# A change to a kernel

A Trainium2 kernel in Tile for eight cores. Each change is traced through the code before it is run; then its result is given, and at the end why.

## The inputs

From the reference program:

~~~python
kernel_name = 'mk_metaformer_d1_conv_nchw2048_r4_c02cf1'
_drawn_inputs = setup_float32
def setup_float32(seed: int=0):
    np.random.seed(seed)
    _w = jnp.asarray
    def _rec_inputs():
        import jax
        import jax.numpy as jnp
        _gk = jax.random.key(0)
        x = -0.0002221 + 1 * jax.random.normal(jax.random.fold_in(_gk, 1), (16, 512, 24, 8), jnp.float32)
        return x
    x = _rec_inputs()
    def _L0_conv_setup():
        import jax, jax.numpy as jnp
        from jax import lax
        import numpy as np
        B, C, H, W = (16, 512, 24, 8)
        CR = C // 8
        key = jax.random.key(0)
        k1, k2, k3, k4 = jax.random.split(key, 4)
        x = jax.random.normal(k1, (B, C, H, W), dtype=jnp.float32)
        fc1_w = jax.random.normal(k2, (CR, C), dtype=jnp.float32) * (1.0 / np.sqrt(C))
        fc2_w = jax.random.normal(k3, (C, CR), dtype=jnp.float32) * (1.0 / np.sqrt(CR))
        sa_w = jax.random.normal(k4, (1, 2, 7, 7), dtype=jnp.float32) * 0.1
        return {'x': x, 'fc1_w': fc1_w, 'fc2_w': fc2_w, 'sa_w': sa_w}
    _L0_conv_all = _L0_conv_setup()
    _L0_conv_in = {k: v for k, v in _L0_conv_all.items() if k in ('fc1_w', 'fc2_w', 'sa_w')}
    del _L0_conv_all
    def _L0_ffn_setup():
        import jax, jax.numpy as jnp
        import numpy as np
        EPS = 1e-05
        def _bitlinear(x, w):
            rms = jax.lax.rsqrt(jnp.maximum(jnp.mean(w * w), EPS))
            w_quant = jnp.clip(jnp.round(w * rms), -1.0, 1.0) / rms
            w_quant = jax.lax.stop_gradient(w_quant - w) + w
            scale = 127.0 / jnp.maximum(jnp.max(jnp.abs(x), axis=-1, keepdims=True), EPS)
            x_quant = jnp.clip(jnp.round(x * scale), -128.0, 127.0) / scale
            x_quant = jax.lax.stop_gradient(x_quant - x) + x
            return jnp.einsum('bsd,fd->bsf', x_quant, w_quant)
        key = jax.random.key(0)
        k1, k2, k3 = jax.random.split(key, 3)
        n_embd, d_ff = (512, 2048)
        B, S = (4, 512)
        x = jax.random.normal(k1, (B, S, n_embd), dtype=jnp.float32)
        w1 = jax.random.normal(k2, (d_ff, n_embd), dtype=jnp.float32) * 0.02
        w2 = jax.random.normal(k3, (n_embd, d_ff), dtype=jnp.float32) * 0.02
        return {'x': x, 'w1': w1, 'w2': w2}
    _L0_ffn_all = _L0_ffn_setup()
    _L0_ffn_in = {k: v for k, v in _L0_ffn_all.items() if k in ('w1', 'w2')}
    del _L0_ffn_all
    return {'x': x, 'L0_conv_fc1_w': _L0_conv_in['fc1_w'], 'L0_conv_fc2_w': _L0_conv_in['fc2_w'], 'L0_conv_sa_w': _L0_conv_in['sa_w'], 'L0_ffn_w1': _L0_ffn_in['w1'], 'L0_ffn_w2': _L0_ffn_in['w2']}
def setup_float32(seed=0):
    import zlib
    import numpy as np
    out = dict(_drawn_inputs(seed))
    spreads = {}
    factors = {}
    for name, (base, spread) in spreads.items():
        noise = np.random.default_rng([zlib.crc32(name.encode()), seed]).standard_normal(out[name].shape)
        drawn = base * np.exp(spread * noise) if base else spread * noise
        out[name] = jnp.asarray(drawn.astype(out[name].dtype))
    for name, factor in factors.items():
        out[name] = (out[name] * factor).astype(out[name].dtype)
    return out
def setup_inputs():
    return {k: jnp.asarray(v).astype(jnp.bfloat16) for k, v in setup_float32(0).items()}
~~~

## The kernel

This version passes the check below.

~~~python
import concourse.bass as bass
from concourse import mybir
from concourse.libnrt import (
    PhysicalAddress,
    get_dma_mask_from_physical,
    logical_to_physical_core_id,
)
from concourse.masks import make_identity
F32 = mybir.dt.float32
BF = mybir.dt.bfloat16
FP16 = mybir.dt.float16
ALU = mybir.AluOpType
ACT = mybir.ActivationFunctionType
AX = mybir.AxisListType
MAGIC = 1536.0
MESH = ("core_a", "core_b", "hbm")
PIECES = {0: [(0, 0, 128), (1, 0, 64)], 1: [(1, 64, 128), (2, 0, 128)]}
def input_shard_spec():
    return {
        "x": (MESH, None, None, None),
        "L0_ffn_w1": (MESH, None),
        "L0_ffn_w2": (None, MESH),
    }
def kernel(tc, ins, outs):
    nc = tc.nc
    x, fc1, fc2, saw = ins["x"], ins["L0_conv_fc1_w"], ins["L0_conv_fc2_w"], ins["L0_conv_sa_w"]
    w1, w2 = ins["L0_ffn_w1"], ins["L0_ffn_w2"]
    out = outs[0]
    V, S, T, G, SY = nc.vector, nc.scalar, nc.tensor, nc.gpsimd, nc.sync
    ET = mybir.EngineType
    with (
        tc.sbuf_pool(name="const", bufs=1) as cp,
        tc.tile_pool(name="dram", bufs=1, space=bass.MemoryType.DRAM) as dp,
        tc.psum_pool(name="ps", bufs=1) as pp,
    ):
        def psA(shape, dt, name):
            return pp.tile(shape, dt, tag="A", bufs=4, name=name)
        def psT(shape, dt, name):
            return pp.tile(shape, dt, tag="T", bufs=2, name=name)
        def psM(shape, dt, name):
            return pp.tile(shape, dt, tag="M", bufs=2, name=name)
        def sb(shape, dt, name):
            return cp.tile(shape, dt, name=name, tag=name, bufs=1)
        sumall = [sb([1, 8, 2], F32, f"sumall{k}") for k in range(2)]
        w1all = [sb([128, 8, 4, 128], BF, f"w1all{i}") for i in range(2)]
        w2all = sb([128, 8, 2, 512], BF, "w2all")
        gath = [sb([128, 8, 384], BF, f"gath{k}") for k in range(4)]
        xs = sb([128, 2, 4, 192], BF, "xs")
        xv = x.rearrange("b (p j) h w -> p b j (h w)", j=4)
        w1r = sb([128, 2, 512], BF, "w1r")
        w2r = sb([128, 4, 256], BF, "w2r")
        fc1r = sb([64, 512], BF, "fc1r")
        fc2r = sb([128, 4, 64], BF, "fc2r")
        pad = sb([94, 15], BF, "pad")
        SY.dma_start(out=xs[:, 0], in_=xv[:, 0])
        SY.dma_start(out=xs[:, 1], in_=xv[:, 1])
        SY.dma_start(out=w1r[:], in_=w1.rearrange("(i p) c -> p i c", i=2))
        SY.dma_start(out=fc1r[:], in_=fc1[:, :])
        SY.dma_start(out=fc2r[:], in_=fc2.rearrange("(p j) r -> p j r", j=4))
        cc_cm = tc.collective(
            replica_groups=[list(range(8))],
            shared_outs=[*[t[:] for t in sumall], *[t[:] for t in w1all], w2all[:], *[g[:] for g in gath]], sems=9)
        cc = cc_cm.__enter__()
        ms_cm = tc.manual_schedule(engines={ET.PE, ET.DVE, ET.Activation, ET.Pool})
        ms_cm.__enter__()
        V.memset(pad[:], 0.0)
        for ch in range(2):
            (S if ch else SY).dma_start(out=pad[ch * 47 + 20:ch * 47 + 27, 4:11], in_=saw[0, ch])
        warm = sb([128, 1], F32, "warm")
        V.memset(warm[:], 0.0)
        S.activation(warm[:], warm[:], ACT.Gelu)
        idb = sb([128, 128], BF, "idb")
        make_identity(nc, idb[:])
        ones = sb([128, 128], F32, "ones")
        V.memset(ones[:], 1.0)
        nhalf = sb([128, 1], F32, "nhalf")
        V.memset(nhalf[:], -0.5)
        phalf = sb([128, 1], F32, "phalf")
        V.memset(phalf[:], 0.5)
        idh = sb([128, 128], FP16, "idh")
        make_identity(nc, idh[:])
        rev = sb([96, 96], BF, "rev")
        G.memset(rev[:], 0.0)
        G.affine_select(out=rev[:], in_=rev[:], compare_op=ALU.not_equal, fill=1.0,
                        base=-95, pattern=[[1, 96]], channel_multiplier=1)
        sel = sb([128, 3, 2], BF, "sel")
        V.memset(sel[:], 0.0)
        V.memset(sel[:, 0, 0:1], 1.0)
        V.memset(sel[0:64, 1, 0:1], 1.0)
        V.memset(sel[64:128, 1, 1:2], 1.0)
        V.memset(sel[:, 2, 1:2], 1.0)
        NP = 47 * 15
        pd = dp.tile([94, 15], BF, name="pd")
        S.dma_start(out=pd[:], in_=pad[:])
        S.dma_start(out=w2r[:], in_=w2.rearrange("(p j) f -> p j f", j=4))
        traw = []
        for hf in range(2):
            t = sb([96, 2, 360], BF, f"thalf{hf}")
            for ch in range(2):
                src = pd[0:1, 0:1]
                src = bass.AP(tensor=src.tensor, offset=src.offset + ch * NP + hf * 12 * 15,
                              ap=[[15, 12], [1, 8], [1, 353]])
                SY.dma_start(out=t[:, ch, 0:353], in_=src)
            traw.append(t)
        xt = [sb([128, 512], BF, f"xt{c}") for c in range(3)]
        xn = [sb([128, 512], BF, f"xn{c}") for c in range(3)]
        px, stt, mv, rs1 = {}, {}, {}, {}
        pT = [pp.tile([128, 2, 384], BF, tag="A", bufs=4, name=f"xnT{h}") for h in range(2)]
        def x_transposes(c, psl, v):
            if c not in px:
                px[c] = psT([128, 512], BF, "xp")
            for j in range(4):
                T.transpose(px[c][psl, j * 128:(j + 1) * 128], v[:, j, :], idb[:])
        def ln1_bn(c):
            st = stt[c] = sb([128, 6], F32, f"st{c}")
            V.bn_stats(st[:], px[c][:])
            S.copy(xt[c][:], px[c][:])
        def ln1_stats(c):
            st = stt[c]
            m = mv[c] = sb([128, 2], F32, f"mv{c}")
            V.bn_aggr(m[:], st[:])
            V.tensor_scalar(out=m[:, 1:2], in0=m[:, 1:2], scalar1=1e-6, scalar2=None, op0=ALU.add)
            rs1[c] = sb([128, 1], F32, f"rs{c}")
            G.tensor_tensor(out=rs1[c][:], in0=m[:, 1:2], in1=nhalf[:], op=ALU.pow)
        def ln1_apply(c):
            V.tensor_scalar(out=xn[c][:], in0=xt[c][:], scalar1=mv[c][:, 0:1], scalar2=rs1[c][:],
                            op0=ALU.subtract, op1=ALU.mult)
        def ln1_transposes(c):
            for j in range(4):
                T.transpose(pT[j // 2][:, j % 2, c * 128:(c + 1) * 128], xn[c][:, j * 128:(j + 1) * 128], idb[:])
        ssum = sb([128, 2], F32, "ssum")
        mysum = sb([1, 2, 2], F32, "mysum")
        grams = {}
        def gram(blocks, k):
            pm = grams[k] = psM([128, 128], F32, "pm_gram")
            for n, blk in enumerate(blocks):
                T.matmul(pm[:], lhsT=blk, rhs=blk, start=(n == 0), stop=(n == len(blocks) - 1))
        def trace(k):
            junk = sb([128, 128], F32, f"gjunk{k}")
            V.tensor_tensor_reduce(out=junk[:], in0=grams[k][:], in1=idb[:], scale=1.0, scalar=0.0,
                                   op0=ALU.mult, op1=ALU.add, accum_out=ssum[:, k:k + 1])
        def send_sum(k):
            pm = psM([1, 2], F32, "pm_sum")
            for n in range(2):
                T.matmul(pm[:, n:n + 1], lhsT=ones[:, 0:1], rhs=ssum[:, k:k + 1], start=True, stop=True)
            return pm
        def send_sum2(k, pm):
            V.tensor_copy(mysum[:, k, :], pm[:])
            inc = cc.remote_dma_broadcast_einops(sumall[k][:], mysum[:, k, :], remote_sem=cc.sems[k],
                                                 repeat="R p f -> S p R f")
            cc.wait_inc(cc.sems[k], inc, acquire=[sumall[k][:]])
        th = [sb([128, 1], F32, f"th{k}") for k in range(2)]
        def threshold(k):
            pm = psM([128, 16], F32, "pm_bc")
            T.matmul(pm[:], lhsT=ones[0:1, :], rhs=sumall[k][:].rearrange("o r k -> o (r k)"), start=True, stop=True)
            return pm
        def threshold2(k, pm):
            gg = sb([128, 1], F32, f"gg{k}")
            V.tensor_reduce(gg[:], pm[:], axis=AX.X, op=ALU.add)
            V.tensor_scalar(out=gg[:], in0=gg[:], scalar1=0.125 / (2048 * 512), scalar2=0.25e-5, op0=ALU.mult, op1=ALU.max)
            G.tensor_tensor(out=th[k][:], in0=gg[:], in1=phalf[:], op=ALU.pow)
        def ternary(k, wt, allt, sem, name):
            sh = [128, 4, wt.shape[-1]] if k == 0 else list(wt.shape)
            pos = sb(sh, BF, f"wpos{name}")
            neg = sb(sh, BF, f"wneg{name}")
            q = sb(sh, BF, f"wq{name}")
            V.tensor_scalar(out=pos[:], in0=wt, scalar1=th[k][:], scalar2=None, op0=ALU.is_gt)
            V.tensor_scalar(out=neg[:], in0=wt, scalar1=-1.0, scalar2=th[k][:], op0=ALU.mult, op1=ALU.is_gt)
            V.tensor_tensor(out=q[:], in0=pos[:], in1=neg[:], op=ALU.subtract)
            fl = allt[:].rearrange("p r a b -> p r (a b)")
            inc = cc.remote_dma_broadcast_einops(fl, q[:].rearrange("p a b -> p (a b)"),
                                                 remote_sem=sem, repeat="R p f -> S p R f")
            cc.wait_inc(sem, inc, acquire=[allt[:]])
        thalf = []
        def conv_compact():
            for hf in range(2):
                tcmp = sb([96, 2, 24, 8], BF, f"tcmp{hf}")
                G.tensor_copy(tcmp[:], traw[hf][:].rearrange("p c (h w) -> p c h w", w=15)[:, :, :, 0:8])
                thalf.append(tcmp[:].rearrange("p c h w -> p c (h w)"))
        tz = {}
        TZ = {"A": (0, 0, 0, 128, 0), "B": (0, 0, 128, 64, 0), "C": (1, 64, 0, 64, 64), "D": (1, 0, 64, 128, 64)}
        for name in "ABCD":
            tz[name] = sb([128, 2, 256], BF, f"tz{name}")
            V.memset(tz[name][:, :, 192 * (1 - TZ[name][0]):192 * (1 - TZ[name][0]) + 64], 0.0)
        def toeplitz(name):
            b, prow, t0, nt, c0 = TZ[name]
            pt = psT([128, 2, 192], BF, "tzp")
            for ch in range(2):
                for hf in range(2):
                    T.matmul(
                        pt[prow:prow + nt, ch, 96 * (1 - hf):96 * (1 - hf) + 96],
                        lhsT=thalf[hf][:, ch, t0:t0 + nt], rhs=rev[:], is_transpose=True)
            S.copy(tz[name][prow:prow + nt, :, c0:c0 + 192], pt[prow:prow + nt, :, :])
        x1 = [sb([128, 512], BF, f"x1_{c}") for c in range(3)]
        xsum = [sb([128, 1], F32, f"xsum{c}") for c in range(3)]
        yy = [sb([128, 512], BF, f"yy_{c}") for c in range(3)]
        xnT = sb([128, 4, 384], BF, "xnT")
        pool = [sb([128, 4, 2], BF, f"pool{b}") for b in range(2)]
        hs = [sb([64, 1], BF, f"hs{b}") for b in range(2)]
        tca = [sb([128, 512], BF, f"tca{b}") for b in range(2)]
        cak2 = [sb([128, 4], BF, f"cak2{b}") for b in range(2)]
        ssb = [sb([128, 2, 2], BF, f"ssb{b}") for b in range(2)]
        tg = [sb([128, 2], F32, f"tg{b}") for b in range(2)]
        pca = {}
        def at_avg(b):
            pv = psM([128, 4], F32, "pm_avg")
            cs = [c for c, _, _ in PIECES[b]]
            for j in range(4):
                for n, c in enumerate(cs):
                    T.matmul(pv[:, j:j + 1], lhsT=xn[c][:, j * 128:(j + 1) * 128], rhs=sel[:, c, b:b + 1],
                             start=(n == 0), stop=(n == len(cs) - 1))
            S.mul(pool[b][:, :, 0], pv[:], 1.0 / 192.0)
        def at_xnT(b):
            bs = slice(b * 192, (b + 1) * 192)
            for h in range(2):
                S.copy(xnT[:, 2 * h:2 * h + 2, bs], pT[h][:, :, bs])
        fold = sb([128, 4, 168], BF, "fold")
        def at_max_fold(b, step):
            o = b * 192
            if step == 0:
                V.tensor_tensor(out=fold[:, :, 0:96], in0=xnT[:, :, o:o + 96], in1=xnT[:, :, o + 96:o + 192], op=ALU.max)
            elif step == 1:
                V.tensor_tensor(out=fold[:, :, 96:144], in0=fold[:, :, 0:48], in1=fold[:, :, 48:96], op=ALU.max)
            elif step == 2:
                V.tensor_tensor(out=fold[:, :, 144:168], in0=fold[:, :, 96:120], in1=fold[:, :, 120:144], op=ALU.max)
            else:
                V.tensor_reduce(pool[b][:, :, 1], fold[:, :, 144:168], axis=AX.X, op=ALU.max)
        def at_max(b, h):
            bs = slice(b * 192, (b + 1) * 192)
            V.tensor_reduce(pool[b][:, 2 * h:2 * h + 2, 1], pT[h][:, :, bs], axis=AX.X, op=ALU.max)
        def at_fc1(b):
            ph = psM([64, 2], F32, "pm_h")
            for j in range(4):
                T.matmul(ph[:], lhsT=fc1T[:, j, :], rhs=pool[b][:, j, :], start=(j == 0), stop=(j == 3))
            return ph
        def at_relu(b, ph):
            hr = sb([64, 2], F32, f"hr{b}")
            V.tensor_scalar(out=hr[:], in0=ph[:], scalar1=0.0, scalar2=0.0, op0=ALU.max, op1=ALU.add, accum_out=hs[b][:])
        def at_fc2(b):
            pc = pca[b] = psA([128, 512], F32, "pca")
            T.matmul(pc[:], lhsT=hs[b][:].to_broadcast([64, 128]), rhs=fc2T[:], start=True, stop=True)
            pk = psM([128, 4], F32, "pm_col")
            for j in range(4):
                T.matmul(pk[:, j:j + 1], lhsT=fc2T[:, j * 128:(j + 1) * 128], rhs=hs[b][:], start=True, stop=True)
            S.activation(tca[b][:], pc[:], ACT.Tanh, scale=0.5)
            cak = sb([128, 4], F32, f"cak{b}")
            S.activation(cak[:], pk[:], ACT.Tanh, scale=0.5)
            return cak
        def at_gain(b, cak):
            V.tensor_scalar(out=tca[b][:], in0=tca[b][:], scalar1=1.0, scalar2=None, op0=ALU.add)
            V.tensor_scalar(out=cak2[b][:], in0=cak[:], scalar1=0.5 / 512, scalar2=0.5 / 512, op0=ALU.mult, op1=ALU.add)
        def at_mean(b):
            psv = psM([128, 2], F32, "pm_sv")
            if b == 0:
                cols = [(0, 0, 128), (1, 128, 192)]
            else:
                cols = [(0, 128, 256), (1, 256, 384)]
            for n, k0, k1_ in cols:
                for j in range(4):
                    T.matmul(psv[0:k1_ - k0, n:n + 1], lhsT=xnT[:, j, k0:k1_], rhs=cak2[b][:, j:j + 1], start=(j == 0), stop=(j == 3))
            for n, k0, k1_ in cols:
                S.copy(ssb[b][0:k1_ - k0, 0, n:n + 1], psv[0:k1_ - k0, n:n + 1])
        def at_y(b):
            for n, (c, p0, p1) in enumerate(PIECES[b]):
                V.tensor_tensor_reduce(out=yy[c][p0:p1, :], in0=tca[b][p0:p1, :], in1=xn[c][p0:p1, :], scale=0.5,
                                       scalar=-3.0e38, op0=ALU.mult, op1=ALU.max,
                                       accum_out=ssb[b][p0:p1, 1, n:n + 1])
        def at_conv(b):
            pg = psM([128, 2], F32, "pm_g")
            for n in range(2):
                k = 0
                for ch in range(2):
                    for pn, (tn, (c, p0, p1)) in enumerate(zip("AB" if b == 0 else "CD", PIECES[b])):
                        T.matmul(pg[:, n:n + 1], lhsT=tz[tn][p0:p1, ch, n * 128:(n + 1) * 128],
                                 rhs=ssb[b][p0:p1, ch, pn:pn + 1], start=(k == 0), stop=(k == 3))
                        k += 1
            S.activation(tg[b][:], pg[:], ACT.Tanh, scale=0.5)
        def at_gate(b):
            V.tensor_scalar(out=tg[b][:], in0=tg[b][:], scalar1=0.5, scalar2=0.5, op0=ALU.mult, op1=ALU.add)
        def at_out(b, n):
            c, p0, p1 = PIECES[b][n]
            V.scalar_tensor_tensor(out=x1[c][p0:p1, :], in0=yy[c][p0:p1, :], scalar=tg[b][p0:p1, n:n + 1],
                                   in1=xt[c][p0:p1, :], op0=ALU.mult, op1=ALU.add, accum_out=xsum[c][p0:p1, :])
        w1v = [w[:].rearrange("p r j f -> p j r f") for w in w1all]
        q1T = [sb([128, 4, 128], BF, f"q1T{c}") for c in range(3)]
        q2T = [sb([128, 16, 128], BF, f"q2T{c}") for c in range(3)]
        k1 = [sb([128, 1], F32, f"k1{c}") for c in range(3)]
        hm = [sb([128, 8], F32, f"hm{c}") for c in range(3)]
        hh = [sb([128, 2048], BF, f"h{c}") for c in range(3)]
        def norm2(c, fill=lambda n: None):
            xc = sb([128, 512], BF, f"xc{c}")
            V.tensor_scalar(out=xc[:], in0=x1[c][:], scalar1=512.0, scalar2=xsum[c][:], op0=ALU.mult, op1=ALU.subtract)
            fill(0)
            sqc = sb([128, 512], BF, f"sqc{c}")
            vs = sb([128, 2], F32, f"vs{c}")
            S.activation(sqc[:], xc[:], ACT.Square, scale=1.0 / 512.0, accum_out=vs[:, 0:1])
            am = sb([128, 4], F32, f"am{c}")
            V.tensor_reduce(am[:, 0:1], xc[:], axis=AX.X, op=ALU.max, apply_absolute_value=True)
            fill(1)
            V.tensor_scalar(out=am[:, 1:2], in0=am[:, 0:1], scalar1=512.0 * 1e-5 * (1e-5 ** 0.5), scalar2=1.0 / 127.0,
                            op0=ALU.max, op1=ALU.mult)
            fill(2)
            V.reciprocal(am[:, 2:3], am[:, 1:2])
            q1 = sb([128, 512], FP16, f"q1{c}")
            V.tensor_scalar(out=q1[:], in0=xc[:], scalar1=am[:, 2:3], scalar2=MAGIC, op0=ALU.mult, op1=ALU.add)
            V.tensor_scalar(out=vs[:, 1:2], in0=vs[:, 0:1], scalar1=1.0 / 512.0, scalar2=1e-5, op0=ALU.mult, op1=ALU.add)
            rs = sb([128, 1], F32, f"rs2{c}")
            G.tensor_tensor(out=rs[:], in0=vs[:, 1:2], in1=nhalf[:], op=ALU.pow)
            return q1, am, rs
        def fc_transposes():
            pt = psT([128, 768], BF, "fcp")
            p1 = pt[:, 0:256].rearrange("p (j r) -> p j r", j=4)
            for j in range(4):
                T.transpose(p1[:, j, :], fc1r[:, j:512:4], idb[0:64, 0:64])
            for j in range(4):
                T.transpose(pt[0:64, 256 + j * 128:256 + (j + 1) * 128], fc2r[:, j, :], idb[:])
            S.copy(fc1T[:], p1)
            S.copy(fc2T[:], pt[0:64, 256:768])
        fc1T = sb([128, 4, 64], BF, "fc1T")
        fc2T = sb([64, 512], BF, "fc2T")
        w1t = sb([128, 4, 256], BF, "w1t")
        w2t = sb([128, 2, 512], BF, "w2t")
        def w1_transposes():
            pt = psT([128, 4, 256], BF, "w1p")
            for j in range(4):
                for i in range(2):
                    T.transpose(pt[:, j, i * 128:(i + 1) * 128], w1r[:, i, j:512:4], idb[:])
            S.copy(w1t[:], pt[:])
        def w2_transposes():
            pt = psT([128, 2, 512], BF, "w2p")
            for j in range(4):
                for i in range(2):
                    T.transpose(pt[:, i, j * 128:(j + 1) * 128], w2r[:, j, i * 128:(i + 1) * 128], idb[:])
            S.copy(w2t[:], pt[:])
        def q1_transposes(c, q1):
            pq = psT([128, 4, 128], FP16, "q1p")
            for j in range(4):
                T.transpose(pq[:, j, :], q1[:, j * 128:(j + 1) * 128], idh[:])
            S.activation(q1T[c][:], pq[:], ACT.Copy, bias=-MAGIC)
        def k1_scale(c, am, rs):
            V.tensor_scalar(out=am[:, 3:4], in0=am[:, 1:2], scalar1=rs[:], scalar2=2.0 / 512.0, op0=ALU.mult, op1=ALU.mult)
            V.tensor_scalar(out=k1[c][:], in0=am[:, 3:4], scalar1=th[0][:], scalar2=None, op0=ALU.mult)
        def mm1_group(c, n):
            pa = psA([128, 512], F32, "pa")
            for j in range(4):
                T.matmul(pa[:], lhsT=q1T[c][:, j, :], rhs=w1v[n // 2][:, j, 4 * (n % 2):4 * (n % 2) + 4, :], start=(j == 0), stop=(j == 3))
            S.activation(hh[c][:, n * 512:(n + 1) * 512], pa[:], ACT.Gelu, scale=k1[c][:])
        def hmax(c, n):
            V.tensor_reduce(hm[c][:, n:n + 1], hh[c][:, n * 512:(n + 1) * 512], axis=AX.X, op=ALU.max, apply_absolute_value=True)
            if n == 3:
                V.tensor_reduce(hm[c][:, 4:5], hm[c][:, 0:4], axis=AX.X, op=ALU.max)
        q2 = [sb([128, 2048], FP16, f"q2{c}") for c in range(3)]
        def quant2(c):
            m = hm[c]
            V.tensor_scalar(out=m[:, 5:6], in0=m[:, 4:5], scalar1=1e-5, scalar2=1.0 / 127.0, op0=ALU.max, op1=ALU.mult)
            V.reciprocal(m[:, 6:7], m[:, 5:6])
            for hf in range(2):
                hs_ = slice(hf * 1024, (hf + 1) * 1024)
                V.tensor_scalar(out=q2[c][:, hs_], in0=hh[c][:, hs_], scalar1=m[:, 6:7], scalar2=MAGIC, op0=ALU.mult, op1=ALU.add)
            V.tensor_scalar(out=m[:, 7:8], in0=m[:, 5:6], scalar1=th[1][:], scalar2=2.0, op0=ALU.mult, op1=ALU.mult)
        def q2_transposes(c, hf, eng):
            pq = psT([128, 8, 128], FP16, "q2p")
            for k in range(8):
                T.transpose(pq[:, k, :], q2[c][:, (hf * 8 + k) * 128:(hf * 8 + k + 1) * 128], idh[:])
            dst = q2T[c][:, hf * 8:hf * 8 + 8, :]
            if eng is S:
                S.activation(dst, pq[:], ACT.Copy, bias=-MAGIC)
            else:
                V.tensor_scalar(out=dst, in0=pq[:], scalar1=-MAGIC, scalar2=None, op0=ALU.add)
        oT = {(b, hf): sb([128, 2, 192], BF, f"oT{b}{hf}") for b in range(2) for hf in range(2)}
        oo = [sb([128, 512], BF, f"o{c}") for c in range(3)]
        ov = out.rearrange("(r b) (p j) h w -> b p r (j h w)", b=2, j=4)
        def send(b, hf):
            k = 2 * b + hf
            sem = cc.sems[5 + k]
            src = oT[b, hf][:].rearrange("p j t -> p (j t)")
            dst = ov[b][:, :, hf * 384:(hf + 1) * 384]
            for arm in tc.SwitchCoreId([ET.Pool, ET.SP], n=256):
                node = arm.node_id_4
                rank = arm.logical % 8
                home = arm.logical - rank
                phys = [logical_to_physical_core_id(home + r, node, trn_type="TRN2") for r in range(8)]
                masks = [get_dma_mask_from_physical(p, phys[0]) for p in phys]
                if rank == 0:
                    cc.wait_entry_barrier(synchronizes=[gath[k][:]])
                    total = sum(bin(m).count("1") for m in masks[1:])
                    SY.dma_start(out=dst[:, 0, :], in_=src)
                    cc.wait_inc(sem, total, acquire=[gath[k][:]])
                    SY.dma_start(out=dst[:, 1:8, :], in_=gath[k][:, 1:8, :])
                else:
                    pa = PhysicalAddress.from_phys(phys[0], node_id=node)
                    cc.remote_dma(gath[k][:, rank, :], src, remote_sem=sem, pid=pa.pnc, routing_id=pa.rid,
                                  dma_engine_mask=masks[rank])
        def mm2(c, cs_, mid=None):
            po = psA([128, cs_.stop - cs_.start], F32, "po")
            for k in range(16):
                n, rr = k // 4, k % 4
                T.matmul(po[:], lhsT=q2T[c][:, k, :], rhs=w2all[:, 4 * (n % 2) + rr, n // 2, cs_], start=(k == 0), stop=(k == 15))
                if mid and k in mid:
                    mid[k]()
            V.scalar_tensor_tensor(out=oo[c][:, cs_], in0=po[:], scalar=hm[c][:, 7:8], in1=x1[c][:, cs_], op0=ALU.mult, op1=ALU.add)
        def out_half(c, hf):
            pq = psT([128, 2, 128], BF, "op")
            for j in range(2):
                jj = 2 * hf + j
                T.transpose(pq[:, j, :], oo[c][:, jj * 128:(jj + 1) * 128], idb[:])
            if c == 0:
                S.copy(oT[0, hf][:, :, 0:128], pq[:])
            elif c == 1:
                S.copy(oT[0, hf][:, :, 128:192], pq[:, :, 0:64])
                S.copy(oT[1, hf][:, :, 0:64], pq[:, :, 64:128])
            else:
                S.copy(oT[1, hf][:, :, 64:192], pq[:])
        H0, H1, FULL = slice(0, 256), slice(256, 512), slice(0, 512)
        x_transposes(0, slice(0, 128), xs[:, 0, :, 0:128])
        x_transposes(1, slice(0, 64), xs[:, 0, :, 128:192])
        ln1_bn(0)
        ln1_stats(0)
        x_transposes(1, slice(64, 128), xs[:, 1, :, 0:64])
        ln1_bn(1)
        ln1_stats(1)
        gram([w1r[:, i, j * 128:(j + 1) * 128] for i in range(2) for j in range(4)], 0)
        ln1_apply(0)
        trace(0)
        fc_transposes()
        ln1_apply(1)
        ln1_transposes(0)
        pm = send_sum(0)
        send_sum2(0, pm)
        ln1_transposes(1)
        at_max(0, 0)
        at_max(0, 1)
        at_avg(0)
        at_xnT(0)
        w1_transposes()
        ph = at_fc1(0)
        at_relu(0, ph)
        pm = threshold(0)
        cak = at_fc2(0)
        threshold2(0, pm)
        conv_compact()
        x_transposes(2, slice(0, 128), xs[:, 1, :, 64:192])
        ln1_bn(2)
        ln1_stats(2)
        toeplitz("A")
        toeplitz("B")
        ternary(0, w1t[:, :, 0:128], w1all[0], cc.sems[2], "1a")
        at_gain(0, cak)
        at_mean(0)
        at_y(0)
        ternary(0, w1t[:, :, 128:256], w1all[1], cc.sems[3], "1b")
        at_conv(0)
        ln1_apply(2)
        ln1_transposes(2)
        at_avg(1)
        at_gate(0)
        at_out(0, 0)
        at_xnT(1)
        toeplitz("C")
        toeplitz("D")
        gram([w2r[:, j, i * 128:(i + 1) * 128] for i in range(2) for j in range(4)], 1)
        n2 = norm2(0)
        w2_transposes()
        q1_transposes(0, n2[0])
        for n in range(4):
            at_max_fold(1, n)
        ph = at_fc1(1)
        trace(1)
        at_out(0, 1)
        at_relu(1, ph)
        cak = at_fc2(1)
        k1_scale(0, n2[1], n2[2])
        mm1_group(0, 0)
        at_gain(1, cak)
        at_mean(1)
        at_y(1)
        pm = send_sum(1)
        send_sum2(1, pm)
        mm1_group(0, 1)
        at_conv(1)
        hmax(0, 0)
        mm1_group(0, 2)
        at_gate(1)
        at_out(1, 0)
        n2 = norm2(1)
        mm1_group(0, 3)
        pm = threshold(1)
        q1_transposes(1, n2[0])
        threshold2(1, pm)
        at_out(1, 1)
        k1_scale(1, n2[1], n2[2])
        n2 = norm2(2)
        mm1_group(1, 0)
        ternary(1, w2t[:], w2all, cc.sems[4], "2")
        mm1_group(1, 1)
        hmax(0, 1)
        q1_transposes(2, n2[0])
        k1_scale(2, n2[1], n2[2])
        mm1_group(1, 2)
        hmax(0, 2)
        hmax(0, 3)
        quant2(0)
        mm1_group(1, 3)
        hmax(1, 0)
        hmax(1, 1)
        mm1_group(2, 0)
        hmax(1, 2)
        q2_transposes(0, 0, S)
        mm1_group(2, 1)
        hmax(1, 3)
        quant2(1)
        mm1_group(2, 2)
        hmax(2, 0)
        q2_transposes(0, 1, S)
        mm1_group(2, 3)
        hmax(2, 1)
        hmax(2, 2)
        hmax(2, 3)
        q2_transposes(1, 0, S)
        quant2(2)
        mm2(0, FULL, {5: lambda: q2_transposes(1, 1, S), 12: lambda: q2_transposes(2, 0, S)})
        mm2(1, H0, {4: lambda: out_half(0, 0), 10: lambda: q2_transposes(2, 1, S)})
        mm2(1, H1, {4: lambda: out_half(0, 1), 9: lambda: (out_half(1, 0), send(0, 0))})
        mm2(2, H0, {6: lambda: (out_half(1, 1), send(0, 1))})
        mm2(2, H1, {6: lambda: (out_half(2, 0), send(1, 0))})
        out_half(2, 1)
        send(1, 1)
        ms_cm.__exit__(None, None, None)
        cc_cm.__exit__(None, None, None)
~~~

## The check

Each version is built for the chip and then run in the instruction-level simulator with its race detector on. The run must end, and the outputs must be finite and agree with the reference within bounds. A version can fail by a data race, a semaphore race, a deadlock, NaN or inf, wrong values, a read of memory that it has not written, or a refusal by the build. The simulator fills memory that was never written with NaN and refuses most reads of bytes that still belong to an earlier tile. Tile gives a tile its slot at its first write; tiles of one tag take their slots in the order in which the code first writes them, while other ready work may be reordered; a deadlock over slots is found when the kernel is built.

## Change 1, to the kernel above

~~~diff
--- before.py
+++ after.py
@@ -52,6 +52,9 @@
         fc1r = sb([64, 512], BF, "fc1r")
         fc2r = sb([128, 4, 64], BF, "fc2r")
         pad = sb([94, 15], BF, "pad")
+        V.memset(pad[:], 0.0)
+        for ch in range(2):
+            (SY if ch else S).dma_start(out=pad[ch * 47 + 20:ch * 47 + 27, 4:11], in_=saw[0, ch])
         SY.dma_start(out=xs[:, 0], in_=xv[:, 0])
         SY.dma_start(out=xs[:, 1], in_=xv[:, 1])
         SY.dma_start(out=w1r[:], in_=w1.rearrange("(i p) c -> p i c", i=2))
@@ -63,9 +66,6 @@
         cc = cc_cm.__enter__()
         ms_cm = tc.manual_schedule(engines={ET.PE, ET.DVE, ET.Activation, ET.Pool})
         ms_cm.__enter__()
-        V.memset(pad[:], 0.0)
-        for ch in range(2):
-            (S if ch else SY).dma_start(out=pad[ch * 47 + 20:ch * 47 + 27, 4:11], in_=saw[0, ch])
         warm = sb([128, 1], F32, "warm")
         V.memset(warm[:], 0.0)
         S.activation(warm[:], warm[:], ACT.Gelu)
@@ -108,17 +108,19 @@
         pT = [pp.tile([128, 2, 384], BF, tag="A", bufs=4, name=f"xnT{h}") for h in range(2)]
         def x_transposes(c, psl, v):
             if c not in px:
-                px[c] = psT([128, 512], BF, "xp")
+                px[c] = (psA if c == 2 else psT)([128, 512], BF, "xp")
             for j in range(4):
                 T.transpose(px[c][psl, j * 128:(j + 1) * 128], v[:, j, :], idb[:])
         def ln1_bn(c):
             st = stt[c] = sb([128, 6], F32, f"st{c}")
             V.bn_stats(st[:], px[c][:])
             S.copy(xt[c][:], px[c][:])
-        def ln1_stats(c):
+        def ln1_stats(c, mid=None):
             st = stt[c]
             m = mv[c] = sb([128, 2], F32, f"mv{c}")
             V.bn_aggr(m[:], st[:])
+            if mid:
+                mid()
             V.tensor_scalar(out=m[:, 1:2], in0=m[:, 1:2], scalar1=1e-6, scalar2=None, op0=ALU.add)
             rs1[c] = sb([128, 1], F32, f"rs{c}")
             G.tensor_tensor(out=rs1[c][:], in0=m[:, 1:2], in1=nhalf[:], op=ALU.pow)
@@ -265,18 +267,17 @@
                 V.tensor_tensor_reduce(out=yy[c][p0:p1, :], in0=tca[b][p0:p1, :], in1=xn[c][p0:p1, :], scale=0.5,
                                        scalar=-3.0e38, op0=ALU.mult, op1=ALU.max,
                                        accum_out=ssb[b][p0:p1, 1, n:n + 1])
-        def at_conv(b):
-            pg = psM([128, 2], F32, "pm_g")
-            for n in range(2):
-                k = 0
-                for ch in range(2):
-                    for pn, (tn, (c, p0, p1)) in enumerate(zip("AB" if b == 0 else "CD", PIECES[b])):
-                        T.matmul(pg[:, n:n + 1], lhsT=tz[tn][p0:p1, ch, n * 128:(n + 1) * 128],
-                                 rhs=ssb[b][p0:p1, ch, pn:pn + 1], start=(k == 0), stop=(k == 3))
-                        k += 1
-            S.activation(tg[b][:], pg[:], ACT.Tanh, scale=0.5)
-        def at_gate(b):
-            V.tensor_scalar(out=tg[b][:], in0=tg[b][:], scalar1=0.5, scalar2=0.5, op0=ALU.mult, op1=ALU.add)
+        def at_conv(b, n):
+            pg = psM([128, 1], F32, "pm_g")
+            k = 0
+            for ch in range(2):
+                for pn, (tn, (c, p0, p1)) in enumerate(zip("AB" if b == 0 else "CD", PIECES[b])):
+                    T.matmul(pg[:], lhsT=tz[tn][p0:p1, ch, n * 128:(n + 1) * 128],
+                             rhs=ssb[b][p0:p1, ch, pn:pn + 1], start=(k == 0), stop=(k == 3))
+                    k += 1
+            S.activation(tg[b][:, n:n + 1], pg[:], ACT.Tanh, scale=0.5)
+        def at_gate(b, n):
+            V.tensor_scalar(out=tg[b][:, n:n + 1], in0=tg[b][:, n:n + 1], scalar1=0.5, scalar2=0.5, op0=ALU.mult, op1=ALU.add)
         def at_out(b, n):
             c, p0, p1 = PIECES[b][n]
             V.scalar_tensor_tensor(out=x1[c][p0:p1, :], in0=yy[c][p0:p1, :], scalar=tg[b][p0:p1, n:n + 1],
@@ -417,75 +418,76 @@
         ln1_bn(0)
         ln1_stats(0)
         x_transposes(1, slice(64, 128), xs[:, 1, :, 0:64])
+        x_transposes(2, slice(0, 128), xs[:, 1, :, 64:192])
         ln1_bn(1)
         ln1_stats(1)
         gram([w1r[:, i, j * 128:(j + 1) * 128] for i in range(2) for j in range(4)], 0)
         ln1_apply(0)
         trace(0)
-        fc_transposes()
+        w1_transposes()
         ln1_apply(1)
         ln1_transposes(0)
         pm = send_sum(0)
         send_sum2(0, pm)
         ln1_transposes(1)
+        ln1_bn(2)
         at_max(0, 0)
-        at_max(0, 1)
+        ln1_stats(2, lambda: at_max(0, 1))
         at_avg(0)
+        fc_transposes()
         at_xnT(0)
-        w1_transposes()
         ph = at_fc1(0)
         at_relu(0, ph)
+        ln1_apply(2)
         pm = threshold(0)
         cak = at_fc2(0)
         threshold2(0, pm)
         conv_compact()
-        x_transposes(2, slice(0, 128), xs[:, 1, :, 64:192])
-        ln1_bn(2)
-        ln1_stats(2)
+        ln1_transposes(2)
         toeplitz("A")
         toeplitz("B")
+        at_avg(1)
+        at_xnT(1)
         ternary(0, w1t[:, :, 0:128], w1all[0], cc.sems[2], "1a")
         at_gain(0, cak)
         at_mean(0)
         at_y(0)
-        ternary(0, w1t[:, :, 128:256], w1all[1], cc.sems[3], "1b")
-        at_conv(0)
-        ln1_apply(2)
-        ln1_transposes(2)
-        at_avg(1)
-        at_gate(0)
+        at_max(1, 0)
+        at_max(1, 1)
+        at_conv(0, 0)
+        at_gate(0, 0)
+        at_conv(0, 1)
         at_out(0, 0)
-        at_xnT(1)
         toeplitz("C")
         toeplitz("D")
-        gram([w2r[:, j, i * 128:(i + 1) * 128] for i in range(2) for j in range(4)], 1)
-        n2 = norm2(0)
-        w2_transposes()
+        ph = at_fc1(1)
+        n2 = norm2(0, lambda n: at_relu(1, ph) if n == 1 else None)
+        cak = at_fc2(1)
         q1_transposes(0, n2[0])
-        for n in range(4):
-            at_max_fold(1, n)
-        ph = at_fc1(1)
-        trace(1)
-        at_out(0, 1)
-        at_relu(1, ph)
-        cak = at_fc2(1)
-        k1_scale(0, n2[1], n2[2])
+        ternary(0, w1t[:, :, 128:256], w1all[1], cc.sems[3], "1b")
+        at_gain(1, cak)
         mm1_group(0, 0)
-        at_gain(1, cak)
         at_mean(1)
         at_y(1)
+        k1_scale(0, n2[1], n2[2])
+        at_gate(0, 1)
+        at_out(0, 1)
+        at_conv(1, 0)
+        at_conv(1, 1)
+        gram([w2r[:, j, i * 128:(i + 1) * 128] for i in range(2) for j in range(4)], 1)
+        mm1_group(0, 1)
+        at_gate(1, 0)
+        at_out(1, 0)
+        trace(1)
+        n2 = norm2(1)
         pm = send_sum(1)
         send_sum2(1, pm)
-        mm1_group(0, 1)
-        at_conv(1)
-        hmax(0, 0)
         mm1_group(0, 2)
-        at_gate(1)
-        at_out(1, 0)
-        n2 = norm2(1)
+        w2_transposes()
         mm1_group(0, 3)
+        q1_transposes(1, n2[0])
+        at_gate(1, 1)
         pm = threshold(1)
-        q1_transposes(1, n2[0])
         threshold2(1, pm)
         at_out(1, 1)
         k1_scale(1, n2[1], n2[2])
~~~

### Trace

1. The hunks, in order.
- Hunk 1 and hunk 2: the `pad` memset and its two `saw` loads move ahead of the `xs` loads and out of the collective and manual schedule. The issuing queues swap, so ch 0 goes to S and ch 1 to SY.
- Hunk 3: `px[2]` moves from tag T to tag A. `ln1_stats` gains a `mid` callback.
- Hunk 4: `at_conv` and `at_gate` take a column `n`. The `pm_g` tile becomes [128, 1] and is allocated once per column (tag M).
- Hunk 5: the call sequence is reordered. It touches `fc_transposes`, `w1_transposes`, the x piece 2 chain, `at_max(1, h)` in place of `at_max_fold`, both ternary sends, `gram` 1, `trace(1)`, `w2_transposes`, and the order of `k1_scale(0, …)` against `mm1_group(0, 0)`.

2. `pad`. The writes are `V.memset(pad[:], 0.0)` and then the DMAs to rows 20..26 and 67..73. The reader is `S.dma_start(out=pd[:], in_=pad[:])`, which is still later in the code. Is an order lost by leaving the manual schedule? The accesses are to one Tile tile, and Tile makes the semaphores for write after write and read after write. Both channels are still loaded, each to its own rows. Closed.

3. Tag A, four slots. First writes now run `px[2]`, `pT[0]`, `pT[1]`, `pca[0]`, `pca[1]`, then `pa` of group (0,0), `pa` of (0,1), `pa` of (0,2), and so on. Does the fifth tile wait on something later than itself? `pca[1]` takes the slot of `px[2]`, whose last readers are `V.bn_stats` and `S.copy(xt[2])` in `ln1_bn(2)`, long before `at_fc2(1)`. The sixth to the eighth, `pa`(0,0) and the two groups after it, can take the slots of `pT[0]`, `pT[1]` and `pca[0]`. The last readers of `pT[0]` and `pT[1]` are `at_xnT(1)` and `at_max(1, 0)`, `at_max(1, 1)`, all before `at_fc1(1)`. `pca[0]` is last read by the Tanh in `at_fc2(0)`. No cycle.

4. Tag T, two slots: `px[0]`, `px[1]`, `w1p`, `fcp`, tz A, B, C, D, `q1p`(0), `w2p`, `q1p`(1). `w1p` follows `ln1_bn(0)`, and `fcp` follows `ln1_bn(1)`. Each later tile is drained by an ACT op inside its own function. `w1p` is 4·256·2 = 2048 bytes, one bank. Closed.

5. Tag M, two slots: gram 0, sum 0, avg 0, h 0, bc 0, col 0, avg 1, sv 0, g(0,0), g(0,1), h 1, col 1, sv 1, g(1,0), g(1,1), gram 1, sum 1, bc 1. The delayed readers are the ones to test.
- bc 0 is read in `threshold2(0, pm)`. The tile two later is avg 1, which is after it.
- h 1 is read in `at_relu(1, ph)` inside `norm2(0)` at `fill(1)`. The tile two later is sv 1, which is after it.
- gram 1 is read by `trace(1)`. The tile two later is bc 1, in `threshold(1)`, after it.
No cycle over slots.

6. `at_conv(b, n)`. The four matmuls write `pg[:]` with start at k=0 and stop at k=3, and the ACT op writes column n of `tg[b]`. Is every column gated before use? Column (0,0): conv, gate, `at_out(0, 0)`. Column (0,1): conv, then `at_gate(0, 1)`, `at_out(0, 1)`. Column (1,0): conv, gate, out. Column (1,1): conv, then `at_gate(1, 1)`, and `at_out(1, 1)` after `threshold2(1, pm)`. The operands `tz` C and D are written by `toeplitz("C")` and `toeplitz("D")` before `at_conv(1, 0)`. Closed.

7. `pool[1]`. Column 0 is written by `S.mul` in `at_avg(1)`, which needs `xn[2]` from `ln1_apply(2)`, now placed earlier. Column 1 is written by `at_max(1, 0)` for j 0..1 and `at_max(1, 1)` for j 2..3, from `pT[h][:, :, 192:384]`. Those columns come from `ln1_transposes(1)` (128..255) and `ln1_transposes(2)` (256..383), both earlier. VectorE may read bf16 from PSUM: the Trainium skill's PSUM page allows any dtype on reads. `at_fc1(1)` follows. `fold` is left with neither writer nor reader. Closed.

8. `norm2`. `norm2(0)` needs all of `x1[0]`, written by `at_out(0, 0)`. `norm2(1)` needs partitions 0..63 from `at_out(0, 1)` and 64..127 from `at_out(1, 0)`; both come before it. The name `n2` still holds the result for piece 0 at `k1_scale(0, n2[1], n2[2])`, since `n2 = norm2(1)` is later. `cak` is rebound by `at_fc2(1)` after `at_gain(0, cak)`. Closed.

9. The expert group order. The printed result is `at_gain(1, cak)`, `mm1_group(0, 0)`, `at_mean(1)`, `at_y(1)`, `k1_scale(0, n2[1], n2[2])`. Inside the group stands `S.activation(hh[c][:, n * 512:(n + 1) * 512], pa[:], ACT.Gelu, scale=k1[c][:])`. Who has written `k1[0]` by then? The tile is made by `k1 = [sb([128, 1], F32, f"k1{c}") for c in range(3)]`, with no memset. Its only writer is `V.tensor_scalar(out=k1[c][:], in0=am[:, 3:4], scalar1=th[0][:], …)` in `k1_scale`. For c = 0 the only call is the one after `at_y(1)`; the earlier call is removed by the diff.

10. Could the scheduler put the write first? Dependencies follow the order in which the code traces accesses. The activation reads `k1[0]` with no earlier write, so it gets no edge from `k1_scale`; the later write would instead be ordered after the read. ACT and DVE are both under `manual_schedule`. Deferral of `scale=` does not exist: it is a [128, 1] operand read by that instruction. Moreover `k1[0]` has its own tag with one slot, given at first write, so at the read the tile has no written bytes. Groups n = 1, 2, 3 of piece 0 come after `k1_scale(0)` and are sound; pieces 1 and 2 have `k1_scale(1, …)` and `k1_scale(2, …)` ahead of `mm1_group(1, 2)`. For piece 1, `k1_scale(1, n2[1], n2[2])` also precedes `mm1_group(1, 0)`. For piece 2 it precedes `mm1_group(2, 0)`. Only group (0,0) is broken.

11. Other moves. `ternary` 1b fills `w1all[1]`, first read by `mm1_group(0, 2)`, which is later. `w1all[0]` from 1a precedes group (0,0). `w2_transposes` precedes `ternary(1, …)`. `fc_transposes` precedes `at_fc1(0)`. No further fault.

12. Weighing. Slots, columns and names hold. One fault is certain on every schedule: the Gelu of `mm1_group(0, 0)` takes its scale from `k1[0]` before the only write of that tile. If the read were let through, the fill would make NaN in `hh[0]`, but the read itself is met first. The forecast is a read of memory never written.

Verdict before the run: it reads memory that it has not written, or goes out of bounds (chance of passing: 3 in 100).

### Result

The version read memory that it had not written, or went out of bounds.

~~~text
concourse.bass_interp.WorkerFailure: Worker process crashed during simulation: 2 (exit code 1), 5 (exit code 1), 6 (exit code 1), 7 (exit code 1), 8 (exit code 1)
Worker 2 raised RuntimeError: Attempt to read data for sbuf tensor k10_218 (id: 73) accessed memory that's uninitialized
(The other workers' errors are in this exception's `raised`, and on stderr.)
~~~

## Trying a fix

Step 9 found this fault. In worker 2's line, `k10_218` is `k1[0]`, the name `f"k1{c}"` at c = 0, read as the Gelu scale of `mm1_group(0, 0)`. A repair must trace `k1_scale(0, …)` before that group; only this call moves back, and the other reordering stays.

~~~diff
--- before.py
+++ after.py
@@ -467,8 +467,8 @@
         ternary(0, w1t[:, :, 128:256], w1all[1], cc.sems[3], "1b")
         at_gain(1, cak)
+        k1_scale(0, n2[1], n2[2])
         mm1_group(0, 0)
         at_mean(1)
         at_y(1)
-        k1_scale(0, n2[1], n2[2])
         at_gate(0, 1)
         at_out(0, 1)
~~~

The scale of group (0,0) then has a writer ahead of it. `am`, `rs` and `th[0]` are all written earlier, and `n2` still belongs to piece 0. No tile is added and the PSUM order stays, so no slot cycle arises. The crash may have hidden a fault in the later reordered calls or over the now unused `fold`, but the slots and columns count out cleanly. Chance of passing: 91 in 100.

The patched version read memory that it had not written, or went out of bounds.

~~~text
concourse.bass_interp.WorkerFailure: Worker process crashed during simulation: 1 (exit code 1), 2 (exit code 1), 3 (exit code 1), 4 (exit code 1), 5 (exit code 1), 6 (exit code 1), 7 (exit code 1), 8 (exit code 1)
Worker 1 raised RuntimeError: Attempt to read data for sbuf tensor hm0_221 (id: 76) accessed memory that's partially uninitialized
(The other workers' errors are in this exception's `raised`, and on stderr.)
~~~

### A second try, on top of the first

The first fault is gone: `k1_scale(0, …)` now precedes its reader, and another fault that the crash hid shows. In worker 1's line, `hm0_221` is `hm[0]`, named by `f"hm{c}"`, and only part of what was read had been written. The change removed `hmax(0, 0)`, which stood after `at_conv(1)`, and added it nowhere. The calls `hmax(0, 1)`, `hmax(0, 2)` and `hmax(0, 3)` write columns 1, 2 and 3. Under `n == 3` the last one then reduces `hm[c][:, 0:4]`, whose column 0 has no writer. A repair must write it after the Gelu of `mm1_group(0, 0)` and before `hmax(0, 3)`. Placing it ahead of `hmax(0, 1)` does that and leaves the moved calls untouched. Pieces 1 and 2 keep all four calls.

~~~diff
--- before.py
+++ after.py
@@ -496,4 +496,5 @@
         ternary(1, w2t[:], w2all, cc.sems[4], "2")
         mm1_group(1, 1)
+        hmax(0, 0)
         hmax(0, 1)
         q1_transposes(2, n2[0])
~~~

All four columns of `hm[0]` are written before the reduction over 0:4, and `hh[0][:, 0:512]` is ready by then. The call takes no new tile or PSUM slot and waits on nothing later. A count of the removed calls against the added ones leaves no other call missing, `at_max_fold` being replaced by `at_max`. What remains is a fault in the final exchange or a numerical bound, both unchanged code. Chance of passing: 93 in 100.

The patched version passed the check.

The pass confirms both repairs together: `k1[0]` and column 0 of `hm[0]` now have writers ahead of their readers. No run tested the second hunk alone, and the patched version was not run on a chip. It cures both faults and gives up only the late place of `k1_scale(0, …)`. By the code, `hmax(0, 0)` could also stand just before `mm1_group(0, 2)`, as it did before the change; that was not run. The first try's "the slots and columns count out cleanly" is false for the columns: column 0 of `hm[0]` had no writer.

## Why change 1 failed

Two rules decide the case. Tile draws its edges from accesses in traced order, so a write traced later cannot feed an earlier read. A reduce over a range of columns needs every one of them written first, and a write of the neighbouring columns does not cover the gap.

Before the change, `k1_scale(0, …)` stood just before `mm1_group(0, 0)`, and `hmax(0, 0)` stood between `at_conv(1)` and `mm1_group(0, 2)`. Neither tile has a memset, so these calls alone protected the reads.

A chip would be harmed (not run): the Trainium skill's ScalarE page has ACTIVATE compute `func(scale * in + bias)`, so leftover SBUF bytes would scale 512 columns of `hh[0]`. The leftover bytes in column 0 of `hm[0]` would enter the maximum from which `quant2(0)` takes its scale.

The trace in hindsight. The forecast was right, and step 9 decided it.

Step 11, "No further fault", is false: the diff removes `hmax(0, 0)` and nowhere restores it, and the second run met that read. Step 1 had already left the removal out of its list. Step 12's "Slots, columns and names hold" fails for the same column of `hm[0]`.

The slot orders in steps 3 to 5 recount correctly. A deadlock over slots is found when the kernel is built, and the failing version reached the simulator, so the build found none; the patched version keeps those slot orders and passes.

To carry over. When a change reorders a long list of helper calls, check for each read that everything it reads, down to the single columns of a reduce, is still written by an earlier call. Where a call is removed and its result is still read, look for the call that restores or replaces it.
